# A change to a kernel

A Trainium2 kernel in raw Bass. Each change is traced through the code before it is run; then its result is given, and at the end why.

## The inputs

The reference program's inputs, by name, type and shape:

~~~text
L0_attn_x: float32 [1, 2048, 128]
L0_attn_W_disp: float32 [128, 256]
L0_attn_W_val: float32 [128, 128]
L0_attn_rel_pos_emb: float32 [64, 16]
L0_attn_W_strain: float32 [16, 16]
L0_attn_W_pos: float32 [16, 16]
L0_attn_W_bond: float32 [16, 1]
L0_attn_W_dmg: float32 [16, 16]
L0_attn_b_dmg: float32 [16]
L0_attn_W_dmg_out: float32 [16, 1]
L0_attn_b_dmg_out: float32 [1]
L0_attn_W_cproj: float32 [128, 128]
L0_ffn_m1: float32 [128, 64]
L0_ffn_m2: float32 [64, 8, 64]
L0_ffn_mb: float32 [8, 64]
L0_ffn_w1: float32 [128, 8, 64]
L0_ffn_w2: float32 [64, 8, 128]
L0_ffn_b2: float32 [128]
L1_attn_in_proj_w: float32 [512, 128]
L1_attn_out_proj_w: float32 [128, 256]
L1_attn_conv_w_f: float32 [256, 4]
L1_attn_conv_b_f: float32 [256]
L1_attn_x_proj_w_f: float32 [40, 256]
L1_attn_dt_proj_w_f: float32 [256, 8]
L1_attn_dt_proj_b_f: float32 [256]
L1_attn_A_log_f: float32 [256, 16]
L1_attn_D_f: float32 [256]
L1_attn_conv_w_r: float32 [256, 4]
L1_attn_conv_b_r: float32 [256]
L1_attn_x_proj_w_r: float32 [40, 256]
L1_attn_dt_proj_w_r: float32 [256, 8]
L1_attn_dt_proj_b_r: float32 [256]
L1_attn_A_log_r: float32 [256, 16]
L1_attn_D_r: float32 [256]
L1_ffn_Wg: float32 [128, 128]
L1_ffn_bg: float32 [128]
L1_ffn_We: float32 [8, 128, 128]
L1_ffn_be: float32 [8, 128]
L2_attn_in_proj_w: float32 [384, 128]
L2_attn_in_proj_b: float32 [384]
L2_attn_out_proj_w: float32 [128, 128]
L2_attn_out_proj_b: float32 [128]
L2_attn_Qp_w: float32 [64, 128]
L2_attn_Qp_b: float32 [64]
L2_attn_Kp_w: float32 [64, 128]
L2_attn_Kp_b: float32 [64]
L2_attn_Vp_w: float32 [128, 128]
L2_attn_Vp_b: float32 [128]
L2_attn_lam: float32 []
L2_attn_ff1_w: float32 [512, 128]
L2_attn_ff1_b: float32 [512]
L2_attn_ff2_w: float32 [128, 512]
L2_attn_ff2_b: float32 [128]
L2_attn_ln1_g: float32 [128]
L2_attn_ln1_b: float32 [128]
L2_attn_ln2_g: float32 [128]
L2_attn_ln2_b: float32 [128]
L2_ffn_w1_w: float32 [512, 128]
L2_ffn_w1_s: float32 [512]
L2_ffn_w2_w: float32 [512, 128]
L2_ffn_w2_s: float32 [512]
L2_ffn_h1_w: float32 [512, 512]
L2_ffn_h1_s: float32 [512]
L2_ffn_h2_w: float32 [512, 512]
L2_ffn_h2_s: float32 [512]
L2_ffn_w3_w: float32 [128, 512]
L2_ffn_w3_s: float32 [128]
L3_attn_w_qkv: float32 [384, 128]
L3_attn_w_o: float32 [128, 128]
L3_ffn_w_gate: int32 [384, 128]
L3_ffn_w_up: int32 [384, 128]
L3_ffn_w_down: int32 [128, 384]
~~~

## The kernel

This version passes the check below. Parts that the changes do not touch are left out, as marked.

~~~python
from contextlib import ExitStack
import concourse.bass as bass
from concourse import mybir
P = 128
T = 2048
TB = T // P
C = 128
CH = 512
NCH = T // CH
F32 = mybir.dt.float32
BF16 = mybir.dt.bfloat16
I32 = mybir.dt.int32
# ... lines 13 to 18 left out
        self.eng, self.sem, self.n, self.base = eng, sem, 0, 0
# ... lines 20 to 34 left out
    def sem(self, name):
        return self.ctx.enter_context(self.nc.semaphore(f"{self.tag}_{name}"))
class Shared:
    pass
def setup_shared(nc, ctx, g, x_dram):
# ... lines 40 to 42 left out
    g.ident = r.sb("ident", [P, P])
# ... lines 44 to 47 left out
    g.ps = ctx.enter_context(nc.psum_tensor("ps", [P, 8 * CH], F32))
    g.x_loaded = [r.sem("x_loaded%d" % q) for q in range(NCH)]
    zeroed, ready = r.sem("ident_zeroed"), r.sem("consts_ready")
    with nc.Block() as block:
        @block.sync
        def _(sp):
            rows = x_dram.rearrange("a (b p) c -> p (a b) c", p=P)
            for q in range(NCH):
                sp.dma_start(g.X[:, 4 * q:4 * q + 4, :], rows[:, 4 * q:4 * q + 4, :]).then_inc(g.x_loaded[q], 16)
        @block.gpsimd
        def _(pool):
            pool.memset(g.ident[:, :], 0.0).then_inc(zeroed, 1)
            pool.wait_ge(zeroed, 1)
            pool.affine_select(out=g.ident[:, :], in_=g.ident[:, :], compare_op=ALU.not_equal, fill=1.0,
                               base=0, pattern=[[-1, P]], channel_multiplier=1).then_inc(ready, 1)
        @block.vector
        def _(dve):
            dve.memset(g.ones[:, :], 1.0).then_inc(ready, 1)
            dve.memset(g.eps[:, :], 1.0e-5).then_inc(ready, 1)
def keep_clock(pe, g, at, count):
    for _ in range(count):
        pe.matmul(g.ps[:, at:at + P], g.ident[:, :], g.ident[:, :], start=True, stop=True)
class Statistics:
    def __init__(self, g, sem, bn=None, mv=None):
        self.bn, self.mv = g.bn if bn is None else bn, g.mv if mv is None else mv
        self.sem, self.n = sem, 0
# ... lines 74 to 78 left out
    def gather(self, eng, blocks):
        eng.wait_ge(self.sem, self.n)
        for b in blocks:
            ins = eng.bn_aggr(self.mv[:, b, :], self.bn[:, b, :])
        return ins
def layernorm_transpose(nc, g, tag, load=None, src=None, affine=None, natural=None, transposed=True, known=False):
    src = g.X if src is None else src
    with ExitStack() as ctx:
# ... lines 87 to 94 left out
        steps, var_ready, std_ready = r.sem("steps"), r.sem("var_ready"), r.sem("std_ready")
# ... lines 96 to 99 left out
        with nc.Block() as block:
            @block.sync
            def _(sp):
                if load is not None:
                    n = load(sp, loads)
                    sp.wait_ge(loads, 16 * n)
            @block.vector
            def _(dve):
# ... lines 108 to 116 left out
                dve.nop().then_inc(var_ready, 1)
# ... lines 118 to 129 left out
                if not plain:
# ... lines 131 to 133 left out
                    dve.tensor_tensor(xn[:, :, :], xn[:, :, :], affine[1].unsqueeze(1).broadcast_to([P, TB, C]), ALU.add).then_inc(norm_ready, TB // 2)
# ... lines 135 to 138 left out
            def _(act):
                act.wait_ge(var_ready, 1)
                act.activation(sd[:, :], ve[:, :], ACT.Sqrt).then_inc(std_ready, 1)
                act.wait_ge(scale_ready, 1)
                for b in range(1, TB, 2):
                    act.activation(xn[:, b, :], src[:, b, :], ACT.Identity, bias=nm[:, b:b + 1], scale=rs[:, b:b + 1]).then_inc(norm_act, 1)
                for q in range(0, NCH if transposed else 0, 2):
                    act.wait_ge(tr_ready, q + 1)
                    act.copy(g.hT[:, q * CH:(q + 1) * CH], g.ps[:, q * CH:(q + 1) * CH]).then_inc(ht_ready, 1)
            @block.tensor
            def _(pe):
                if transposed and load is not None and tag != "ln0":
                    keep_clock(pe, g, 7 * CH, 20)
                for b in range(TB if transposed else 0):
                    pe.wait_ge(norm_ready if b % 2 == 0 or affine is not None else norm_act, b // 2 + 1 if affine is None else TB // 2)
                    last = pe.transpose(g.ps[:, b * P:(b + 1) * P], xn[:, b, :], g.ident[:, :])
                    if b % 4 == 3:
                        last.then_inc(tr_ready, 1)
# ... lines 157 to 181 left out
class LayerNorm:
    def __init__(self, nc, g, ctx, tag, load, first_bank, known=False):
        r = Room(nc, ctx, tag)
        self.g, self.load, self.at = g, load, first_bank * CH
# ... lines 186 to 190 left out
        self.steps, self.var_ready, self.std_ready, self.scale_ready = r.sem("steps"), r.sem("var_ready"), r.sem("std_ready"), r.sem("scale_ready")
# ... lines 192 to 209 left out
    def copy(self, eng, fn, q):
        eng.wait_ge(self.turned, q + 1)
        fn(self.g.hT[:, q * CH:(q + 1) * CH], self.g.ps[:, self.at + q * CH:self.at + (q + 1) * CH]).then_inc(self.copied[q % 2], 1)
# ... lines 213 to 222 left out
        step = Steps(dve, self.steps)
# ... lines 224 to 249 left out
def bond_attention(nc, g, I):
# ... lines 251 to 256 left out
    TPG = 8
    TPP = GPP * TPG
# ... lines 259 to 263 left out
    with ExitStack() as ctx:
# ... lines 265 to 281 left out
        with ExitStack() as ctx2:
            r2 = Room(nc, ctx2, "l0w")
# ... lines 284 to 313 left out
            sel, zr, head_mask = r2.sem("mask_steps"), r2.sem("zeroed"), r2.sem("head_mask_ready")
            built, tr_ps, tr_sb = r2.sem("blocks_built"), r2.sem("wd_transposed"), r2.sem("wdT_copied")
            comb, pos_ps = r2.sem("weights_combined"), r2.sem("pos_in_psum")
            ln = LayerNorm(nc, g, ctx2, "ln0", load, 4)
            with nc.Block() as block:
                @block.sync
                def _(sp):
                    ln.sync(sp)
                    sp.wait_ge(zr, 1)
                    for par in range(2):
                        for b in range(4):
                            sp.dma_start(band[par, b], zero[:, :]).then_inc(band_zeroed, 16)
# ... lines 326 to 339 left out
                def _(act):
                    ln.scalar(act)
# ... lines 342 to 358 left out
                def _(dve):
# ... lines 360 to 365 left out
                    def combine():
# ... lines 367 to 372 left out
                        dve.tensor_copy(wposr[:, :, :], wpos[:, :].unsqueeze(1).broadcast_to([BD, HH, BD])).then_inc(built, 1)
# ... lines 374 to 422 left out
        def place(s):
            p, rest = divmod(s, TPP)
            dg, rest = divmod(rest, TPG)
            k, n = divmod(rest, 4)
            return p, p // 2, p % 2, dg, k, n
# ... lines 428 to 431 left out
        with nc.Block() as block:
# ... lines 433 to 558 left out
            def _(dve):
# ... lines 560 to 607 left out
                def normalise(p):
# ... lines 609 to 615 left out
                    dve.tensor_tensor(O[:, :, hf * W:(hf + 1) * W].rearrange("p b (h e) -> p b h e", e=HS), vp[:, :, :, 0:HS],
                                      rs[:, :, :].unsqueeze(3).broadcast_to([P, 4, HH, HS]), ALU.mult).then_inc(o_done, 1)
# ... lines 618 to 665 left out
                def late_normalise(h):
# ... lines 667 to 672 left out
                    dve.tensor_tensor(O[:, bs, W:2 * W].rearrange("p b (h e) -> p b h e", e=HS), vp[:, :, :, 0:HS],
                                      rs[:, bs, :].unsqueeze(3).broadcast_to([P, 2, HH, HS]), ALU.mult).then_inc(o_done, 1)
# ... lines 675 to 703 left out
            def _(pool):
                for s in range(NT):
                    p, q, hf, dg, k, n = place(s)
                    if s % TPG in D_AT:
                        continue
                    out, _, i = slot(s)
                    if s % TPP == 0:
                        pool.wait_ge(atb_ready, p + 1)
                    if i >= NP_:
                        pool.wait_ge(reduced, (i - NP_) // NP_ * TPG + i % NP_ + 1)
                    pool.tensor_tensor(out, window(s), atb[:, p % 2, :].unsqueeze(1).broadcast_to([P, 4, CH]),
                                       ALU.subtract).then_inc(diff_pool, 1)
# ... lines 716 to 783 left out
def masked_ffn(nc, g, I):
# ... lines 785 to 787 left out
    with ExitStack() as ctx:
# ... lines 789 to 796 left out
        def load(sp, s):
# ... lines 798 to 802 left out
            sp.dma_start(b2[:, :], I["L0_ffn_b2"].rearrange("(a c) -> a c", a=1).broadcast_to([P, C])).then_inc(s, 16)
# ... lines 804 to 811 left out
        lr_ps, lr_sb, const, steps = r.sem("lr_in_psum"), r.sem("lr_copied"), r.sem("const_ready"), r.sem("steps")
# ... lines 813 to 815 left out
        with nc.Block() as block:
            @block.gpsimd
            def _(pool):
                pool.iota(pri[:, :], [[-1, D2]], base=D2, channel_multiplier=0, allow_small_or_imprecise_dtypes=True).then_inc(const, 1)
                pool.tensor_tensor(g.X[:, :, :], g.X[:, :, :], b2[:, :].unsqueeze(1).broadcast_to([P, TB, C]), ALU.add).then_inc(xb, 1)
                pool.wait_ge(const, 2)
                for b in range(TB):
                    pool.wait_ge(hot, b + 1)
                    if b >= 2:
                        pool.wait_ge(act_ready, b - 1)
                    pool.tensor_tensor(pr[:, b % 2, :].rearrange("p (x y) -> p x y", x=D1), eq[:, b % 2, :].rearrange("p (x y) -> p x y", x=D1),
                                       pri[:, :].unsqueeze(1).broadcast_to([P, D1, D2]), ALU.mult).then_inc(tied, 1)
# ... lines 828 to 878 left out
            def _(act):
                for q in range(NCH):
                    act.wait_ge(lr_ps, q + 1)
                    act.copy(lr[0:DL, q * CH:(q + 1) * CH], g.ps[0:DL, (4 + q) * CH:(5 + q) * CH]).then_inc(lr_sb, 1)
                for b in range(TB + 1):
                    if b < TB:
# ... lines 885 to 887 left out
                        act.copy(midT[:, b % 2, :], g.ps[:, (4 + b % 2) * CH:(5 + b % 2) * CH]).then_inc(mt, 1)
                    if b:
                        act.wait_ge(yps, b)
                        act.copy(g.X[:, b - 1, :], g.ps[:, (6 + (b - 1) % 2) * CH:(6 + (b - 1) % 2) * CH + C]).then_inc(xad, 1)
            @block.vector
            def _(dve):
                step = Steps(dve, steps)
                dve.memset(lr[DL:DL + 1, :], 1.0).then_inc(const, 1)
                grp = lambda ap: ap.rearrange("p (x y) -> p x y", x=D1)
                def mask(b):
# ... lines 898 to 902 left out
                    ins = dve.tensor_tensor(grp(eq[:, b % 2, :]), lg, mx[:, b % 2, :].unsqueeze(2).broadcast_to([P, D1, D2]), ALU.is_equal)
                    step(ins)
                    dve.nop().then_inc(hot, 1)
                    dve.nop().then_inc(eqd, 1)
                def pick(b):
# ... lines 908 to 910 left out
                    step(dve.tensor_tensor(grp(eq[:, b % 2, :]), p3, px[:, b % 2, :].unsqueeze(2).broadcast_to([P, D1, D2]), ALU.is_equal))
# ... lines 912 to 921 left out
def mamba(nc, g, I):
    DI, NS, KW, R = 256, 16, 4, 8
    HV = DI // P
    DIRS = ("f", "r")
    PADT = KW - 1
    NB = 2 * NS
    with ExitStack() as ctx:
        r = Room(nc, ctx, "l1a")
        win = r.sb("win", [C, 2 * DI])
# ... lines 931 to 936 left out
        Al = r.sb("A", [P, 2, HV, NS])
        Dp = r.sb("D", [P, 2, HV])
        xc = r.sb("xc", [P, 2, HV, T])
        dt = r.sb("dt", [P, 2, HV, T])
        dtx = r.sb("dtx", [P, 2, HV, T])
        U = r.sb("U", [P, HV, T])
        bcd = nc.dram_tensor("l1a_bc", [2, NB, T], F32, kind="Internal").ap()
        def load(sp, s):
# ... lines 945 to 949 left out
            ld(win[:, :], I["L1_attn_in_proj_wT"])
            ld(wout[:, :, :], I["L1_attn_out_proj_wT"].rearrange("(h p) c -> p h c", p=P))
            for i, d in enumerate(DIRS):
# ... lines 953 to 960 left out
                ld(Dp[:, i, :], I[f"L1_attn_D_{d}"].rearrange("(h p) -> p h", p=P))
            return n
        layernorm_transpose(nc, g, "ln2", load)
        TH = T // 2
        NBS = 3
        Bs = r.sb("Bs", [P, NBS, TH])
        b_loaded = [r.sem("b_loaded%d" % k) for k in range(NBS)]
        sz = xc[:, 0, :, :]
        with ExitStack() as ctx1:
            r1 = Room(nc, ctx1, "l1p")
            xi = r1.sb("xi", [P, HV, PADT + T + PADT])
            ef = r1.sb("e", [P, HV, T])
            u = r1.sb("u", [P, HV, T])
            wxT = r1.sb("wxT", [R, 2, HV, P])
            wv = r1.sb("wv", [P, 2, HV, DI])
            bc = [dt[0:NB, 1, 0, :], dt[0:NB, 1, 1, :]]
            e = [ef[:, :, :], xi[:, :, 0:T]]
            xps, xcp, convd, sil = r1.sem("x_in_psum"), r1.sem("x_copied"), r1.sem("conv_done"), r1.sem("silu_done")
            wtr, wtc, wvp, wvc = r1.sem("wx_transposed"), r1.sem("wxT_copied"), r1.sem("wv_in_psum"), r1.sem("wv_copied")
# ... lines 980 to 986 stand in the diff
                @block.sync
                def _(sp):
                    for i in range(2):
                        sp.wait_ge(bccp, i + 1)
                        sp.dma_start(bcd[i], bc[i]).then_inc(stored[i], 16)
                        sp.wait_ge(stored[i], 16)
# ... lines 993 to 998 stand in the diff
                        for q in range(NCH):
                            mm = pe.matmul(g.ps[:, h * T + q * CH:h * T + (q + 1) * CH], win[:, h * P:(h + 1) * P],
                                           g.hT[:, q * CH:(q + 1) * CH], start=True, stop=True)
                        mm.then_inc(xps, 1)
                    pe.wait_ge(xcp, 2)
                    for i in range(2):
                        for k in range(HV):
                            n = HV * i + k
                            mm = pe.transpose(g.ps[0:R, n * P:(n + 1) * P], wx[:, i, k, NB:], g.ident[:, :])
# ... lines 1008 to 1015 left out
                    def v_half(i, h, k):
                        for q in range(NCH):
                            mm = pe.matmul(g.ps[:, v_at(i, h) + q * CH:v_at(i, h) + (q + 1) * CH], wv[:, i, k, h * P:(h + 1) * P],
                                           xc[:, i, k, q * CH:(q + 1) * CH], start=(k == 0), stop=(k == HV - 1))
                        return mm
                    def rows(i):
                        for q in range(NCH):
                            for k in range(HV):
                                mm = pe.matmul(g.ps[0:NB, i * T + q * CH:i * T + (q + 1) * CH], wx[:, i, k, 0:NB], xc[:, i, k, q * CH:(q + 1) * CH],
                                               start=(k == 0), stop=(k == HV - 1))
                        mm.then_inc(bcps, 1)
                    def z_rows(h):
                        for q in range(NCH):
                            mm = pe.matmul(g.ps[:, h * T + q * CH:h * T + (q + 1) * CH], win[:, DI + h * P:DI + (h + 1) * P],
                                           g.hT[:, q * CH:(q + 1) * CH], start=True, stop=True)
                        mm.then_inc(zps, 1)
                    for k in range(HV):
                        pe.wait_ge(sil, k + 1)
# ... lines 1034 to 1039 left out
                    pe.wait_ge(sil, 2 * HV)
# ... lines 1041 to 1055 left out
                def _(act):
                    act.activation(Al[:, :, :, :], Al[:, :, :, :], ACT.Exp).then_inc(aready, 1)
                    for h in range(HV):
                        act.wait_ge(xps, h + 1)
                        act.copy(xi[:, h, PADT:PADT + T], g.ps[:, h * T:(h + 1) * T]).then_inc(xcp, 1)
                    act.wait_ge(wtr, 1)
                    act.copy(wxT[:, :, :, :].rearrange("r i k p -> r (i k p)"), g.ps[0:R, 0:CH]).then_inc(wtc, 1)
                    act.wait_ge(wvp, 1)
                    act.copy(wv[:, :, :, :].rearrange("p i k d -> p (i k d)"), g.ps[:, CH:3 * CH]).then_inc(wvc, 1)
                    def silu(n):
                        act.wait_ge(convd, n + 1)
                        act.activation(xc[:, n // HV, n % HV, :], xc[:, n // HV, n % HV, :], ACT.Silu).then_inc(sil, 1)
                    def copy_rows(i):
                        act.wait_ge(bcps, i + 1)
                        act.copy(bc[i], g.ps[0:NB, i * T:(i + 1) * T]).then_inc(bccp, 1)
                    def split(n):
                        i, h = divmod(n, HV)
# ... lines 1073 to 1078 left out
                    def exps(n):
                        i, h = divmod(n, HV)
                        act.wait_ge(vcp, n + 1)
                        act.activation(e[i][:, h, :], e[i][:, h, :], ACT.Exp, scale=-1.0).then_inc(ed, 1)
                    def logs(n):
                        i, h = divmod(n, HV)
# ... lines 1085 to 1106 left out
                    for h in range(HV):
                        act.wait_ge(zps, h + 1)
                        act.wait_ge(dtd, HV)
                        act.wait_ge(skipd, HV)
                        act.activation(sz[:, h, :], g.ps[:, h * T:(h + 1) * T], ACT.Silu)
                @block.vector
                def _(dve):
                    step = Steps(dve, steps)
# ... lines 1115 to 1118 left out
                    def conv(n):
                        i, h = divmod(n, HV)
                        dve.wait_ge(xcp, h + 1)
                        at = [(k if i == 0 else 2 * PADT - k) for k in range(KW)]
                        step(dve.tensor_scalar(xc[:, i, h, :], xi[:, h, at[0]:at[0] + T], cw[:, i, h, 0:1], cb[:, i, h:h + 1], ALU.mult, ALU.add))
                        for k in range(1, KW):
                            ins = dve.scalar_tensor_tensor(xc[:, i, h, :], xi[:, h, at[k]:at[k] + T], cw[:, i, h, k:k + 1], xc[:, i, h, :],
                                                           ALU.mult, ALU.add)
# ... lines 1127 to 1140 stand in the diff
                        if i:
                            dve.wait_ge(ld_, h + 1)
                        dve.tensor_scalar(u[:, h, :], e[i][:, h, :], 1.0, None, ALU.add).then_inc(ud, 1)
                    def softplus(n):
                        i, h = divmod(n, HV)
                        dve.wait_ge(ud, n + 1)
                        dve.wait_ge(ld_, n + 1)
                        step(dve.scalar_tensor_tensor(u[:, h, :], u[:, h, :], 1.0, e[i][:, h, :], ALU.subtract, ALU.subtract))
                        step(dve.tensor_tensor(dt[:, i, h, :], dt[:, i, h, :], u[:, h, :], ALU.subtract))
                        dve.wait_ge(relud, n + 1)
                        step(dve.tensor_tensor(dt[:, i, h, :], dtx[:, i, h, :], dt[:, i, h, :], ALU.add))
                    def times_x(n):
                        i, h = divmod(n, HV)
# ... lines 1154 to 1161 stand in the diff
                    times_x(0)
                    softplus(1)
                    one_more(2)
                    one_more(3)
                    times_x(1)
                    softplus(2)
# ... lines 1168 to 1170 left out
        NG = 4
        SPG = NS * HV
        M = NG * SPG
        NCS, NDB, NHC = 4, 5, 4
        EVERY, LAG = 3, 2
        with ExitStack() as ctx2:
            r2 = Room(nc, ctx2, "l1s")
            Cs = r2.sb("Cs", [P, NCS, TH])
            db = r2.sb("dBx", [P, NDB, TH])
            hc = r2.sb("hc", [P, NHC, TH])
            state = r2.sb("state", [P, 2, SPG])
            hs = r2.sb("h_for_pool", [P, 2, TH])
# ... lines 1183 to 1189 stand in the diff
                n, h = divmod(rest, HV)
                i, half = ((0, 0), (0, 1), (1, 1), (1, 0))[gr]
                return gr, i, half, n, h
            def hpair(m):
# ... lines 1194 to 1199 stand in the diff
                if m - pool_turns(m):
                    eng.wait_ge(weighed, m - pool_turns(m))
                if pool_turns(m):
                    eng.wait_ge(weighed_pool, pool_turns(m))
            with nc.Block() as block:
                @block.sync
                def _(sp):
                    for k in range(M // HV):
                        gr, i, half, n, h = place(HV * k)
                        at = slice(half * TH, (half + 1) * TH)
                        if k >= NBS:
                            sp.wait_ge(dbd, HV * (k - NBS + 1))
                            sp.dma_start(Bs[:, k % NBS, :], bcd[i, n, at].unsqueeze(0).broadcast_to([P, TH])).then_inc(b_loaded[k % NBS], 16)
                        if k >= NCS:
                            wait_weighed(sp, HV * (k - NCS + 1))
                        sp.dma_start(Cs[:, k % NCS, :], bcd[i, NS + n, at].unsqueeze(0).broadcast_to([P, TH])).then_inc(c_loaded[k % NCS], 16)
                @block.gpsimd
                def _(pool):
                    def spread(m):
                        gr, i, half, n, h = place(m)
                        k = m // HV
                        pool.wait_ge(b_loaded[k % NBS], 16 * (k // NBS + 1))
                        if m >= NDB:
                            pool.wait_ge(scd, m - NDB + 1)
                        pool.tensor_tensor(db[:, m % NDB, :], dtx[:, i, h, half * TH:(half + 1) * TH], Bs[:, k % NBS, :],
                                           ALU.mult).then_inc(dbd, 1)
                    def weigh(m):
                        k = m // HV
                        pool.wait_ge(c_loaded[k % NCS], 16 * (k // NCS + 1))
                        pool.wait_ge(scd, m + 1)
                        if m >= NHC:
                            pool.wait_ge(accd, m - NHC + 1)
                        pool.tensor_tensor(hc[:, m % NHC, :], hs[:, m // EVERY % 2, :], Cs[:, k % NCS, :], ALU.mult).then_inc(weighed_pool, 1)
                    for m in range(M + LAG):
                        if m < M:
                            spread(m)
                        if m >= LAG and on_pool(m - LAG):
                            weigh(m - LAG)
                @block.scalar
# ... lines 1239 to 1263 stand in the diff
                            mm = pe.matmul(g.ps[:, (b + 8) % 16 * C:((b + 8) % 16 + 1) * C], U[:, h, b * P:(b + 1) * P], wout[:, h, :],
                                           start=(h == 0), stop=(h == HV - 1))
                        mm.then_inc(yps, 1)
                    pe.wait_ge(weighed, M - pool_turns(M))
                    pe.wait_ge(weighed_pool, pool_turns(M))
                    pe.wait_ge(gated, HV)
                    for b in range(TB // 2, TB):
                        out(b)
                    pe.wait_ge(gated, 2 * HV)
                    for b in range(TB // 2):
# ... lines 1274 to 1280 stand in the diff
                        first = 0.0 if gr % 2 == 0 else state[:, i, n * HV + h:n * HV + h + 1]
                        dve.wait_ge(dad, m + 1)
                        dve.wait_ge(dbd, m + 1)
                        if gr % 2:
# ... lines 1285 to 1320 stand in the diff
                        dve.tensor_tensor(g.X[:, 4 * q:4 * q + 4, :], g.X[:, 4 * q:4 * q + 4, :],
                                          g.ps[:, o:o + CH].rearrange("p (b c) -> p b c", c=C), ALU.add).then_inc(xad, 1)
def gated_experts(nc, g, I):
    E = 8
    ROUND = 12582912.0
    with ExitStack() as ctx:
        r = Room(nc, ctx, "l1f")
# ... lines 1328 to 1332 left out
        def load(sp, s):
            sp.dma_start(wg[:, :], I["L1_ffn_Wg"]).then_inc(s, 16)
            sp.dma_start(bg[:, :, :], I["L1_ffn_bg"].rearrange("(a b c) -> a b c", a=1, b=1).broadcast_to([1, 4, C])).then_inc(s, 16)
# ... lines 1336 to 1353 left out
        const, steps, lps, expd, hot = r.sem("const_ready"), r.sem("steps"), r.sem("logits_in_psum"), r.sem("exp_done"), r.sem("expert_known")
        otr, ocp, zps, bps, bcp = r.sem("onehot_transposed"), r.sem("onehot_copied"), r.sem("z_in_psum"), r.sem("bias_in_psum"), r.sem("bias_copied")
# ... lines 1356 to 1362 left out
        with nc.Block() as block:
            @block.sync
            def _(sp):
                ln.sync(sp)
            @block.gpsimd
            def _(pool):
                psteps_ = Steps(pool, psteps)
                pool.iota(pri[:, :], [[-1, C]], base=C, channel_multiplier=0, allow_small_or_imprecise_dtypes=True).then_inc(const, 1)
                for b in range(TB):
                    pool.wait_ge(yd, b + 1)
                    pool.wait_ge(bcp, b // 4 + 1)
                    pool.wait_ge(probd, b // 4 + 1)
                    psteps_(pool.tensor_tensor(o[:, b % 2, :], acc[:, b // 4 % 2, b % 4, :], y[:, b % 4, :], ALU.add))
                    psteps_(pool.tensor_scalar(o[:, b % 2, :], o[:, b % 2, :], 0.0, pr[:, b:b + 1], ALU.max, ALU.mult))
                    pool.tensor_tensor(g.X[:, b, :], g.X[:, b, :], o[:, b % 2, :], ALU.add).then_inc(xad, 1)
            @block.tensor
            def _(pe):
# ... lines 1380 to 1391 left out
                def experts(b):
# ... lines 1393 to 1400 left out
                    mm.then_inc(zps, 1)
                def transposes(q):
# ... lines 1403 to 1405 left out
                    for b in range(4):
                        mm = pe.transpose(g.ps[0:E, 2 * CH + b * P:2 * CH + (b + 1) * P], oh[:, 4 * q + b, :], g.ident[:, :])
# ... lines 1408 to 1430 left out
            def _(act):
# ... lines 1432 to 1438 left out
                def onehot_copy(q):
# ... lines 1440 to 1442 left out
                    act.copy(ohT[:, q % 2, :], g.ps[0:E, 2 * CH:3 * CH]).then_inc(ocp, 1)
                def bias_copy(q):
# ... lines 1445 to 1447 left out
                    act.copy(acc[:, q % 2, :, :].rearrange("p b c -> p (b c)"), g.ps[:, 3 * CH:4 * CH]).then_inc(bcp, 1)
                def mask(b):
                    act.wait_ge(zps, b + 1)
# ... lines 1451 to 1463 left out
            def _(dve):
# ... lines 1465 to 1493 left out
                def choose(b):
                    k = b % 2
                    if k == 0:
                        dve.wait_ge(zps, b + 1)
                        dve.tensor_tensor(z[:, 0, :, :], g.ps[:, z_at(b):z_at(b) + 2 * CH].rearrange("p (e f) -> p e f", e=E),
                                          oh[:, b, :].unsqueeze(2).broadcast_to([P, E, C]), ALU.mult).then_inc(zrd[0], 1)
# ... lines 1500 to 1527 left out
def head_prepare(nc, g, ctx, tag, wqkv, bias, q_scale, k_scale, early):
# ... lines 1529 to 1546 left out
    def stack_q(sp, hg, qc, sem, guard=True):
# ... lines 1548 to 1554 left out
    def stack_k(sp, hg, slot, sem, cols=slice(0, T)):
# ... lines 1556 to 1572 left out
    with ExitStack() as ctx1:
        r1 = Room(nc, ctx1, tag + "p")
# ... lines 1575 to 1587 left out
        qps, qcp, steps, split = r1.sem("qk_in_psum"), r1.sem("qk_copied"), r1.sem("steps"), r1.sem("split")
        k_stored, q_stored = [r1.sem("k_stored0"), r1.sem("k_stored1")], [r1.sem("q_stored0"), r1.sem("q_stored1")]
        vps, vcp, onesd, ones_in = r1.sem("v_in_psum"), r1.sem("v_copied"), r1.sem("ones_ready"), r1.sem("ones_stacked")
        squared, selr, nps, kmd = r1.sem("squared"), r1.sem("head_rows"), r1.sem("norms_in_psum"), r1.sem("kmax_done")
        krow, krd, kcol, kcd = r1.sem("kmax_in_row"), r1.sem("kmax_row_ready"), r1.sem("kmax_in_column"), r1.sem("kmax_column_ready")
        und, umd, urow, flagged = r1.sem("guard_done"), r1.sem("guard_max_done"), r1.sem("guard_max_in_row"), r1.sem("flag_ready")
        gsplit, gstored = r1.sem("guard_split"), r1.sem("guard_stored")
        sps, mxd, tr, split2, mst = r1.sem("scores_in_psum"), r1.sem("max_done"), r1.sem("max_transposed"), r1.sem("max_split"), r1.sem("max_stored")
        gstk = r1.sem("group_stacked")
# ... lines 1597 to 1617 left out
        with nc.Block() as block:
            @block.gpsimd
            def _(pool):
                pool.memset(sel[:, :], 1.0).then_inc(selr, 1)
                pool.wait_ge(selr, 1)
                pool.affine_select(out=sel[:, :], in_=sel[:, :], compare_op=ALU.is_ge, fill=0.0, base=0, pattern=[[-HS, 2 * NH]],
                                   channel_multiplier=1).then_inc(selr, 1)
                pool.wait_ge(selr, 2)
                pool.affine_select(out=sel[:, :], in_=sel[:, :], compare_op=ALU.is_ge, fill=0.0, base=HS - 1, pattern=[[HS, 2 * NH]],
                                   channel_multiplier=-1).then_inc(selr, 1)
                pool.memset(onesb[:, :], 1.0).then_inc(onesd, 1)
                pool.memset(Va[:, :, :, HS:HS + 1], 1.0)
            @block.tensor
            def _(pe):
# ... lines 1632 to 1644 left out
                pe.matmul(g.ps[0:1, 0:P], km[:, 0:1], g.ident[:, :], start=True, stop=True).then_inc(krow, 1)
# ... lines 1646 to 1653 left out
                pe.matmul(g.ps[0:1, 0:P], km[:, 2:3], g.ident[:, :], start=True, stop=True).then_inc(urow, 1)
# ... lines 1655 to 1710 left out
            def _(dve):
# ... lines 1712 to 1724 left out
                dve.tensor_copy(kr[:, 1:5, :], kr[:, 0:1, :].broadcast_to([1, NCH, 2 * NH])).then_inc(krd, 1)
# ... lines 1726 to 1741 left out
                else:
                    dve.wait_ge(vps, 1)
                    dve.tensor_tensor(Va[:, :, :, 0:HS], g.ps[:, T:2 * T].rearrange("p (b h e) -> p b h e", b=TB, e=HS),
                                      bias[2].rearrange("p (h e) -> p h e", e=HS).unsqueeze(1).broadcast_to([P, TB, NH, HS]), ALU.add).then_inc(vcp, 1)
# ... lines 1746 to 1763 left out
            def _(sp):
                sp.wait_ge(onesd, 1)
                sp.dma_start(Ks[PR:KR, :, :, :].rearrange("p s h t -> p (s h) t"),
                             onesb[:, :].unsqueeze(1).broadcast_to([3, 2 * 4 * NCH, CH])).then_inc(ones_in, 16)
# ... lines 1768 to 1879 left out
def head_attention(nc, g, tag, wqkv, bias, q_scale, k_scale, out_scale, OT):
    with ExitStack() as ctx:
# ... lines 1882 to 1893 left out
        steps, azero, kept, back = r3.sem("steps"), r3.sem("acc_zeroed"), r3.sem("sums_stored"), [r3.sem("sums_loaded0"), r3.sem("sums_loaded1")]
# ... lines 1895 to 1906 left out
        with nc.Block() as block:
# ... lines 1908 to 1959 left out
            def _(sp):
                hd.stack_first(sp)
                hd.stack_second(sp)
                for seg in range(NSEG):
# ... lines 1964 to 1975 left out
                    sp.dma_start(den[rows, qc, :], sums[hg * 4:hg * 4 + 4, HS:HS + 1, cols].broadcast_to([4, HS, QC])).then_inc(back[seg % 2], 16)
            @block.scalar
            def _(act):
                for m in range(NBLK):
                    seg, kt = divmod(m, ABLK)
                    for j in range(4):
                        turn = act_turn(m, j)
                        act.wait_ge(sps, turn + 1)
                        if j == 0 and m >= 2:
                            s2, k2 = divmod(m - 2, ABLK)
                            act.wait_ge(pvd[1], s2 * TB + k2 + 1 + (k2 > VECTOR_AT))
                        act.activation(pT[:, (4 * m + j) % NPT, :], g.ps[:, slot(turn)], ACT.Exp).then_inc(expd, 1)
# ... lines 1988 to 2029 left out
    at, lo, hi, w, d, st, mv, Z, sd, u, v, ok, cut, need, junk = R.at, R.lo, R.hi, R.w, R.d, R.st, R.mv, R.Z, R.sd, R.u, R.v, R.ok, R.cut, R.need, R.rest
# ... lines 2031 to 2070 left out
        for end, sign in ((lo, 1.0), (hi, -1.0)):
# ... lines 2072 to 2080 left out
def find_rest(dve, step, E, R, found, found_high, kept, drain):
    rest, top, place, drop, cut, need = R.rest, R.top, R.place, R.drop, R.cut, R.need
# ... lines 2083 to 2134 left out
def dual_attention(nc, g, I):
    R, DFF = 64, 512
# ... lines 2137 to 2139 left out
    with ExitStack() as ctx:
# ... lines 2141 to 2146 left out
        with ExitStack() as ctxh:
# ... lines 2148 to 2159 left out
            def load(sp, s):
                sp.dma_start(w[:, :, :].rearrange("c i o -> c (i o)"), I["L2_attn_in_proj_wT"]).then_inc(s, 16)
                sp.dma_start(bqk[:, :], I["L2_attn_in_proj_b"][0:2 * C].rearrange("(i p) -> p i", p=P), allow_slow_non_contiguous=True).then_inc(s, 16)
                sp.dma_start(bv[:, :], I["L2_attn_in_proj_b"][2 * C:3 * C].rearrange("(a c) -> a c", a=1).broadcast_to([P, C])).then_inc(s, 16)
# ... lines 2164 to 2167 left out
                sp.dma_start(lam[:, 0:1], I["L2_attn_lam"].rearrange("(p a) -> p a", a=1).broadcast_to([P, 1]), allow_slow_non_contiguous=True).then_inc(s, 16)
                n = 8
                for i, nm in enumerate(("out_proj_b", "Vp_b", "ff2_b", "ln1_g", "ln1_b", "ln2_g", "ln2_b")):
                    sp.dma_start(rows[:, i, :], I["L2_attn_" + nm].rearrange("(a c) -> a c", a=1).broadcast_to([P, C])).then_inc(s, 16)
# ... lines 2172 to 2181 left out
                def _(dve):
                    dve.tensor_scalar(bqk[:, 0:1], bqk[:, 0:1], QS, None, ALU.mult).then_inc(prep, 1)
                    dve.tensor_scalar(bp[:, 0:1], bp[:, 0:1], R ** -0.5, None, ALU.mult)
                    dve.tensor_scalar(lam[:, 1:2], lam[:, 0:1], -1.0, None, ALU.mult).then_inc(prep, 1)
                    dve.wait_ge(sig, 1)
                    dve.tensor_scalar(rows[:, 0, :], rows[:, 0, :], sc[:, 0:1], None, ALU.mult).then_inc(brow, 1)
                @block.scalar
                def _(act):
                    act.wait_ge(prep, 2)
                    act.activation(sc[:, :], lam[:, :], ACT.Sigmoid).then_inc(sig, 1)
# ... lines 2192 to 2205 left out
            for half in range(2):
                blocks = range(half * HB, (half + 1) * HB)
                with ExitStack() as ctx2:
                    r2 = Room(nc, ctx2, f"l2q{half}")
# ... lines 2210 to 2213 left out
                    qps, vps, vcp = r2.sem("qk_in_psum"), r2.sem("v_in_psum"), r2.sem("v_copied")
                    qcp, kcp = r2.sem("q_and_even_k_copied"), r2.sem("odd_k_copied")
                    sps, hmx, mxd, exd, vst = r2.sem("scores_in_psum"), r2.sem("half_max_done"), r2.sem("max_done"), r2.sem("exp_done"), r2.sem("v_stored")
                    with nc.Block() as block:
                        @block.gpsimd
                        def _(pool):
                            if half == 0:
                                pool.tensor_tensor(dense[:, :, :], dense[:, :, :], rows[:, 0, :].unsqueeze(1).broadcast_to([P, TB, C]), ALU.add)
# ... lines 2222 to 2273 left out
                        def _(dve):
# ... lines 2275 to 2277 left out
                            if half == 0:
                                dve.wait_ge(vps, 1)
                                dve.tensor_tensor(V[:, :, :], g.ps[:, 0:T].rearrange("p (b c) -> p b c", c=C),
                                                  rows[:, 1, :].unsqueeze(1).broadcast_to([P, TB, C]), ALU.add).then_inc(vcp, 1)
# ... lines 2282 to 2290 left out
                        def _(sp):
                            if half == 0:
                                sp.wait_ge(vcp, 1)
                                sp.dma_start(vdram, V[:, :, :]).then_inc(vst, 16)
                                hd.stack_first(sp)
                                sp.wait_ge(vst, 16)
                with ExitStack() as ctx34:
                    r34 = Room(nc, ctx34, f"l2r{half}")
                    S.rest = r34.sb("rest", [P, 2, T])
                    vin = r34.sem("v_loaded")
                    with ExitStack() as ctx3:
                        r3 = Room(nc, ctx3, f"l2x{half}")
                        pT = r3.sb("pT", [P, NPT, QC])
                        S.at, S.lo, S.hi, S.w, S.d = [r3.sb(nm, [P, 2, HB]) for nm in ("at", "lo", "hi", "width", "move")]
# ... lines 2305 to 2307 left out
                        steps, fsteps, gsteps, kept, found = r3.sem("steps"), r3.sem("fast_steps"), r3.sem("general_steps"), r3.sem("rows_kept"), r3.sem("rest_found")
# ... lines 2309 to 2311 left out
                        with nc.Block() as block:
                            @block.tensor
                            def _(pe):
                                head_segments(pe, g, hd, pT, hps, expd, accr, pvd, first, first + HSEG)
                            @block.scalar
                            def _(act):
                                head_exps(act, g, pT, hps, expd, pvd, first, first + HSEG)
                            @block.sync
                            def _(sp):
# ... lines 2321 to 2338 left out
                                sp.dma_start(S.rest[:, 0, :], vdram.rearrange("p b c -> p (b c)")).then_inc(vin, 16)
                                sums_out(3)
                            @block.vector
                            def _(dve):
# ... lines 2343 to 2360 left out
                                with dve.Else():
                                    find_rest(dve, Steps(dve, fsteps), E, S, found, found_high, kept, drain)
                                drain(3)
                            @block.gpsimd
                            def _(pool):
                                pool.wait_ge(flagged, 1)
                                flag = pool.value_load(general[0:1, half:half + 1], min_val=0, max_val=1)
                                with pool.If(flag < 1):
                                    for b in range(HB):
                                        pool.wait_ge(found, b + 1)
                                        pool.tensor_tensor(E[:, b, 0:T // 2], E[:, b, 0:T // 2], S.rest[:, b % 2, 0:T // 2], ALU.subtract).then_inc(kept, 1)
                                        pool.wait_ge(found_high, b + 1)
                                        pool.tensor_tensor(E[:, b, T // 2:T], E[:, b, T // 2:T], S.rest[:, b % 2, T // 2:T], ALU.subtract).then_inc(kept, 1)
                    with ExitStack() as ctx4:
# ... lines 2375 to 2382 left out
                        summed, steps, fin = r4.sem("rows_summed"), r4.sem("steps"), r4.sem("sparse_done")
# ... lines 2384 to 2386 left out
                        with nc.Block() as block:
                            @block.sync
                            def _(sp):
                                if half == 0:
                                    hd.stack_next(sp, HSEG - 1)
                                else:
                                    sp.wait_ge(kept_o, 64 * NSEG)
                                    sp.dma_start(OT[:, :], hd.sums[:, 0:HS, :]).then_inc(oin, 16)
                                    sp.dma_start(den[:, :], hd.sums[:, HS:HS + 1, :].broadcast_to([NH, HS, T])).then_inc(oin, 16)
# ... lines 2396 to 2431 left out
                            def _(act):
                                def sums_copy(q):
                                    act.wait_ge(ops, TB * (q + 1))
                                    act.copy(sT[:, q, :], g.ps[:, (4 + q) * CH:(5 + q) * CH]).then_inc(ocp, 1)
                                for q in range(HQ):
                                    for kt in range(TB):
# ... lines 2438 to 2441 left out
                                        act.copy(pW[:, n % NW, :], g.ps[:, (n % 4) * CH:(n % 4 + 1) * CH]).then_inc(pcp, 1)
# ... lines 2443 to 2492 left out
        with ExitStack() as ctx4:
# ... lines 2494 to 2496 left out
            loaded, steps = r4.sem("ff_loaded"), r4.sem("steps")
# ... lines 2498 to 2505 left out
            with nc.Block() as block:
                @block.sync
                def _(sp):
                    load_ff(sp, loaded)
# ... lines 2510 to 2557 left out
                def _(pool):
                    pool.wait_ge(turned, NCH)
                    pool.tensor_tensor(x1[:, :, :], x1[:, :, :], rows[:, 2, :].unsqueeze(1).broadcast_to([P, TB, C]), ALU.add).then_inc(add, 1)
                    pool.tensor_tensor(g.X[:, :, :], g.X[:, :, :], rows[:, 6, :].unsqueeze(1).broadcast_to([P, TB, C]), ALU.add).then_inc(xb, 1)
                @block.vector
                def _(dve):
                    step = Steps(dve, steps)
                    def copy(q):
                        dve.wait_ge(turned, q + 1)
                        dve.tensor_copy(g.hT[:, q * CH:(q + 1) * CH], g.ps[:, T + q * CH:T + (q + 1) * CH]).then_inc(ht_dve, 1)
# ... lines 2568 to 2603 left out
def ternary_ffn(nc, g, I):
    H = 512
    K = H // P
    with ExitStack() as ctx:
# ... lines 2608 to 2632 left out
        zps, gel = r.sem("hidden_in_psum"), r.sem("gelu_done")
# ... lines 2634 to 2637 left out
            def _(sp):
                ln.sync(sp)
# ... lines 2640 to 2743 left out
            def _(sp):
                ln.sync(sp)
# ... lines 2746 to 2772 left out
            def _(act):
                ln.scalar(act)
                for n in range(N1):
                    act.wait_ge(gps, n + 1)
                    if n >= 2:
                        act.wait_ge(had, n - 1)
                    act.activation(sl[:, n % 2, :], g.ps[:, (n % 2) * CH:(n % 2 + 1) * CH], ACT.Silu).then_inc(sid, 1)
# ... lines 2780 to 2795 left out
    S = T
# ... lines 2797 to 2811 left out
            def _(pe):
                for b in range(TB):
                    pe.matmul(g.ps[:, T + b * P:T + (b + 1) * P], OT[:, b * P:(b + 1) * P], wo[:, :], start=True, stop=True).then_inc(yps, 1)
            @block.vector
            def _(dve):
                for q in range(NCH):
                    dve.wait_ge(yps, 4 * q + 4)
                    dve.tensor_tensor(g.X[:, 4 * q:4 * q + 4, :], g.X[:, 4 * q:4 * q + 4, :],
                                      g.ps[:, T + q * CH:T + (q + 1) * CH].rearrange("p (b c) -> p b c", c=C), ALU.add).then_inc(xad, 1)
# ... lines 2821 to 2826 left out
            def _(sp):
                sp.dma_start(out.rearrange("a (b p) c -> p (a b) c", p=P), g.X[:, :, :]).then_inc(stored, 16)
                sp.wait_ge(stored, 16)
# ... lines 2830 to 2834 left out
        def _(pool):
            pool.sem_clear(range(min(used), max(used) + 1))
def build_program(nc, I, out, layers=LAYERS):
# ... lines 2838 to 2869 left out
    I = {k[3:]: nc.dram_tensor(k, a.shape, mybir.dt.from_np(a.dtype), kind="ExternalInput").ap() for k, a in arrays.items()}
# ... lines 2871 to 2874 left out
~~~

## The check

Each version is built for the chip and then run in the instruction-level simulator with its race detector on. The run must end, and the outputs must be finite and agree with the reference within bounds. A version can fail by a data race, a semaphore race, a deadlock, NaN or inf, wrong values, a read of memory that it has not written, or a refusal by the build. The simulator fills memory that was never written with NaN and refuses most reads of bytes that still belong to an earlier tile.

## Change 1, to the kernel above

~~~diff
--- before.py
+++ after.py
@@ -980,7 +980,7 @@
             bcps, bccp, vps, vcp = r1.sem("bc_in_psum"), r1.sem("bc_copied"), r1.sem("v_in_psum"), r1.sem("v_copied")
             ed, ud, ld_, steps, relud, dtd = r1.sem("exp_done"), r1.sem("u_done"), r1.sem("ln_done"), r1.sem("steps"), r1.sem("relu_done"), r1.sem("dt_done")
             aready, stored = r1.sem("a_exp"), [r1.sem("bc_stored0"), r1.sem("bc_stored1")]
-            skipd, zps = r1.sem("skip_done"), r1.sem("z_in_psum")
+            skipd, zps, diag = r1.sem("skip_done"), r1.sem("z_in_psum"), r1.sem("skip_weights_ready")
             def v_at(i, h):
                 return (h if i == 0 else 1 - h) * T
             with nc.Block() as block:
@@ -993,6 +993,11 @@
                         if i == 0:
                             for k in range(NBS):
                                 sp.dma_start(Bs[:, k, :], bcd[0, k, 0:TH].unsqueeze(0).broadcast_to([P, TH])).then_inc(b_loaded[k], 16)
+                @block.gpsimd
+                def _(pool):
+                    pool.wait_ge(xps, HV)
+                    for h in range(HV):
+                        pool.tensor_tensor(win[:, h * P:(h + 1) * P], g.ident[:, :], Dp[:, 1, h:h + 1].broadcast_to([P, P]), ALU.mult).then_inc(diag, 1)
                 @block.tensor
                 def _(pe):
                     for h in range(HV):
@@ -1127,14 +1132,9 @@
                             if k < KW - 1:
                                 step(ins)
                         ins.then_inc(convd, 1)
-                    def skip(n):
-                        i, h = divmod(n, HV)
-                        dve.wait_ge(sil, n + 1)
-                        if i == 0:
-                            dve.tensor_scalar(U[:, h, :], xc[:, 0, h, :], Dp[:, 0, h:h + 1], None, ALU.mult).then_inc(skipd, 1)
-                        else:
-                            dve.wait_ge(skipd, h + 1)
-                            dve.scalar_tensor_tensor(U[:, h, :], xc[:, 1, h, :], Dp[:, 1, h:h + 1], U[:, h, :], ALU.mult, ALU.add).then_inc(skipd, 1)
+                    def skip(h):
+                        dve.wait_ge(sil, h + 1)
+                        dve.tensor_scalar(U[:, h, :], xc[:, 0, h, :], Dp[:, 0, h:h + 1], None, ALU.mult).then_inc(skipd, 1)
                     def one_more(n):
                         i, h = divmod(n, HV)
                         dve.wait_ge(ed, n + 1)
@@ -1154,8 +1154,8 @@
                         dve.tensor_tensor(dtx[:, i, h, :], dt[:, i, h, :], xc[:, i, h, :], ALU.mult).then_inc(dtd, 1)
                     for n in range(2 * HV):
                         conv(n)
-                    for n in range(2 * HV):
-                        skip(n)
+                    for h in range(HV):
+                        skip(h)
                     one_more(0)
                     one_more(1)
                     softplus(0)
@@ -1183,7 +1183,7 @@
             c_loaded = [r2.sem("c_loaded%d" % k) for k in range(NCS)]
             dad, dbd, scd, saved = r2.sem("dA_done"), r2.sem("dBx_done"), r2.sem("scan_done"), r2.sem("state_saved")
             weighed, weighed_pool = r2.sem("weighed"), r2.sem("weighed_by_pool")
-            accd, y_read, s1 = r2.sem("accumulated"), r2.sem("y_read"), r2.sem("steps")
+            accd, y_read = r2.sem("accumulated"), r2.sem("y_read")
             gated, yps, xad = r2.sem("gated"), r2.sem("y_in_psum"), r2.sem("x_added")
             def place(m):
                 gr, rest = divmod(m, SPG)
@@ -1194,6 +1194,14 @@
                 return g.ps[:, m % 2 * TH:(m % 2 + 1) * TH]
             def on_pool(m):
                 return m % EVERY == EVERY - 1
+            def last_of(m):
+                gr, i, half, n, h = place(m)
+                to = hs[:, m // EVERY % 2, :] if on_pool(m) else hpair(m)
+                end = 0 if i else TH - 1
+                return state[:, i, n * HV + h:n * HV + h + 1], to[:, end:end + 1]
+            def saved_up_to(m):
+                gr, rest = divmod(m, SPG)
+                return (gr + 1) // 2 * SPG + (rest + 1 if gr % 2 == 0 else 0)
             def pool_turns(m):
                 return m // EVERY
             def wait_weighed(eng, m):
@@ -1239,25 +1247,44 @@
                 def _(act):
                     for m in range(M):
                         gr, i, half, n, h = place(m)
+                        if m >= 2 and place(m - 2)[0] % 2 == 0:
+                            act.wait_ge(scd, m - 1)
+                            act.copy(*last_of(m - 2)).then_inc(saved, 1)
                         if m >= 2 and on_pool(m - 2):
                             act.wait_ge(scd, m - 1)
                         elif m >= 2:
                             act.wait_ge(weighed, m - 1 - pool_turns(m - 1))
                         act.activation(hpair(m), dt[:, i, h, half * TH:(half + 1) * TH], ACT.Exp,
                                        scale=Al[:, i, h, n:n + 1]).then_inc(dad, 1)
+                        if m == SPG + 3:
+                            for k in range(HV):
+                                act.wait_ge(accd, SPG - HV + k + 1)
+                                act.copy(U[:, k, 0:TH], g.ps[:, (4 + 2 * k) * CH:(6 + 2 * k) * CH]).then_inc(y_read, 1)
                 @block.tensor
                 def _(pe):
+                    def seed(gr, half, h):
+                        for q in range(2):
+                            at = slice(half * TH + q * CH, half * TH + (q + 1) * CH)
+                            y = g.ps[:, (4 + 2 * h + q) * CH:(5 + 2 * h + q) * CH]
+                            if gr != 2:
+                                pe.matmul(y, g.ident[:, :], U[:, h, at], start=True, stop=False)
+                            if gr >= 2:
+                                pe.matmul(y, win[:, h * P:(h + 1) * P], xc[:, 1, h, at], start=False, stop=False)
                     for m in range(M):
                         gr, i, half, n, h = place(m)
                         if on_pool(m):
                             pe.wait_ge(weighed_pool, pool_turns(m + 1))
                         else:
                             pe.wait_ge(weighed, m + 1 - pool_turns(m + 1))
-                        if n == 0 and gr:
-                            pe.wait_ge(y_read, HV * (gr - 1) + h + 1)
+                        if n == 0:
+                            if gr == 1:
+                                pe.wait_ge(y_read, h + 1)
+                            if gr == 3:
+                                pe.wait_ge(gated, h + 1)
+                            seed(gr, half, h)
                         for q in range(2):
                             mm = pe.matmul(g.ps[:, (4 + 2 * h + q) * CH:(5 + 2 * h + q) * CH], g.ident[:, :],
-                                           hc[:, m % NHC, q * CH:(q + 1) * CH], start=(n == 0), stop=(n == NS - 1))
+                                           hc[:, m % NHC, q * CH:(q + 1) * CH], start=False, stop=(n == NS - 1 and gr != 1))
                         mm.then_inc(accd, 1)
                     def out(b):
                         for h in range(HV):
@@ -1274,7 +1301,6 @@
                         out(b)
                 @block.vector
                 def _(dve):
-                    step = Steps(dve, s1)
                     def scan(m):
                         gr, i, half, n, h = place(m)
                         view = slice(None, None, -1) if i else slice(None)
@@ -1285,36 +1311,30 @@
                             dve.wait_ge(saved, gr // 2 * SPG + m % SPG + 1)
                         if on_pool(m) and m >= 2 * EVERY:
                             dve.wait_ge(weighed_pool, pool_turns(m) - 1)
+                            dve.wait_ge(saved, saved_up_to(m - 2 * EVERY))
                         to = hs[:, m // EVERY % 2, :] if on_pool(m) else hpair(m)
                         dve.tensor_tensor_scan(to[:, view], hpair(m)[:, view], db[:, m % NDB, view], first,
                                                ALU.mult, ALU.add).then_inc(scd, 1)
-                        dve.wait_ge(scd, m + 1)
-                        if gr % 2 == 0:
-                            end = 0 if i else TH - 1
-                            dve.tensor_copy(state[:, i, n * HV + h:n * HV + h + 1], to[:, end:end + 1]).then_inc(saved, 1)
                     def weigh(m):
                         k = m // HV
+                        dve.wait_ge(scd, m + 1)
                         dve.wait_ge(c_loaded[k % NCS], 16 * (k // NCS + 1))
                         if m >= NHC:
                             dve.wait_ge(accd, m - NHC + 1)
                         dve.tensor_tensor(hc[:, m % NHC, :], hpair(m), Cs[:, k % NCS, :], ALU.mult).then_inc(weighed, 1)
-                    def gather(gr):
+                    def gate(gr):
                         _, i, half, _, _ = place(gr * SPG)
                         at = slice(half * TH, (half + 1) * TH)
                         for h in range(HV):
-                            y = g.ps[:, (4 + 2 * h) * CH:(6 + 2 * h) * CH]
                             dve.wait_ge(accd, gr * SPG + SPG - HV + h + 1)
-                            step(dve.tensor_tensor(U[:, h, at], U[:, h, at], y, ALU.add))
-                            dve.nop().then_inc(y_read, 1)
-                            if i:
-                                dve.tensor_tensor(U[:, h, at], U[:, h, at], sz[:, h, at], ALU.mult).then_inc(gated, 1)
+                            dve.tensor_tensor(U[:, h, at], sz[:, h, at], g.ps[:, (4 + 2 * h) * CH:(6 + 2 * h) * CH], ALU.mult).then_inc(gated, 1)
                     for m in range(M):
                         scan(m)
                         if not on_pool(m):
                             weigh(m)
-                        if m % SPG == HV - 1 and m > SPG:
-                            gather(m // SPG - 1)
-                    gather(NG - 1)
+                        if m == 3 * SPG + HV - 1:
+                            gate(2)
+                    gate(3)
                     for q in (2, 3, 0, 1):
                         dve.wait_ge(yps, 4 * ((q + 2) % 4) + 4)
                         o = (q + 2) % 4 * CH
~~~

### Trace

1. Hunks in order.
- Semaphore `diag` is added.
- A GpSimd block in `l1p` waits `xps >= 2` and writes `ident * Dp[:,1,h]` into `win[:, 0:256]`.
- `skip` keeps only direction 0, and its loop shrinks to 2 trips, so `skipd` ends at 2.
- `s1` and the scan block's `step` are removed.
- Helpers `last_of` and `saved_up_to` are added.
- ScalarE takes over the `state` copy (`saved`) and copies banks 4–7 to `U[:, k, 0:TH]` (`y_read`).
- TensorE gains `seed` with new start flags and waits on `y_read` and `gated`.
- VectorE loses the state copy, moves the `scd` wait into `weigh`, gains a `saved` wait, and `gather` becomes `gate`.
Constants: SPG=32, M=128, TH=1024; groups (i, half) are (0,0), (0,1), (1,1), (1,0).

2. Does the GpSimd write to `win` meet a reader? The x matmuls read `win[:, h*P:(h+1)*P]`, with `xps` on the last matmul of each h. The Trainium skill, "TensorE: Matmul & The Clock Gate", states that matmuls complete in program order, so `xps >= 2` covers all eight. `z_rows` reads columns 256–511, which are disjoint. All operands are SBUF fp32. `diag` is never waited on; `seed` reads `win` in a later block, across the boundary that also hands `dt` and `dtx` from `l1p` to the scan block.

3. Is `xc[:,0]` overwritten as `sz` too early? The writer waits `act.wait_ge(skipd, HV)`. Both remaining skips are the readers of `xc[:,0]`, and 2 is now the final count. `xc[:,1]` has no later writer in the printed lines, so the seed sees the silu output. Lines 1168–1170 are left out.

4. Does the arithmetic survive? Group 0 seeds `U` half 0 (D0·xc0) with start=True and adds 16 terms; ScalarE stores that into `U` half 0. Group 1 seeds `U` half 1 with start=True and never stops. Group 2 adds diag(D1)·xc1 and its terms with start=False onto the same banks. Group 3 seeds the stored half 0 with start=True, then adds diag·xc1. Each matmul writes one bank, 4+2h+q, over 128 partitions, so each start clears only its own group's bits. The totals match the old `gather`.

5. Bank 4–7 ordering. ScalarE at m=35 waits `accd >= 31+k`: matmuls for m=30 (h=0) and m=31 (h=1), the last of group 0. TensorE at m=32 waits `y_read >= 1` before reseeding banks 4–5, at m=33 `y_read >= 2` for banks 6–7. `gate(2)` waits `accd >= 95+h`; the seed at m=96+h waits `gated >= h+1`. Group 3's seed reads `U` half 0, written under `y_read`, which TensorE has already waited on. `gate(3)` writes `U` half 0 after `accd >= 127+h`, later than the seeds at m=96, 97. These close.

6. Can the new waits cycle? ScalarE reaching m=35 needs `weighed` for m=33: the wait is `34 - 11 = 23`, and m=0..33 has 23 non-pool turns. `weigh(33)` waits `accd >= 30`, which is group 0 work. GpSimd `spread(35)` precedes `weigh(35)`, and `weigh(32)` on GpSimd needs `accd >= 29`. `weigh(36)` needs `accd >= 33`, which follows `y_read >= 1`, given at m=35 without needing 36. For `gate(2)` after `weigh(97)`: `accd >= 96` needs GpSimd `weigh(95)`, issued after `spread(97)`, which needs `scd >= 93`. `weigh(97)` needs `accd >= 94`. No cycle appears here.

7. Counts of `saved`. Copies occur for m-2 in 0..31 and 64..95, 64 in total. `scan(32)` waits `saved >= 1`, `scan(63)` 32, `scan(96)` 33, `scan(127)` 64, given at ScalarE m=97. `saved_up_to(2)` = 3; for m=35 (gr 1) it is 32; for m=65 it is 32+2 = 34; for m=98 it is 64. At `scan(104)` 64 was posted at m=97. For pool turns the copy of `hs` slot `m//3 % 2` is thus finished before `scan(m+6)` reuses it: `scan(8)` waits `saved >= 3`, the copy of m=2.

8. The copy for non-pool turns reads `hpair(m-2)`, which is `g.ps[:, m % 2 * TH : ...]`, the same banks 0–1 or 2–3 as `hpair(m)`. Trip m=2 on ScalarE:
`act.wait_ge(scd, 1)`;
`act.copy(state[:,0,0:1], ps[:, 1023:1024])`, bank 1;
`act.wait_ge(weighed, 1)`;
`act.activation(hpair(2), ...)`, writing banks 0–1.
On VectorE, trip 0 is `scan(0)`, then `weigh(0)`: `dve.wait_ge(scd, 1)` and `tensor_tensor(hc[:,0,:], hpair(0), Cs...)`, reading `ps[:, 0:1024]`, banks 0–1 on all 128 partitions. What orders ScalarE's read of bank 1 against VectorE's read of bank 1? Both are released by `scd >= 1`. The `weighed` wait stands after the copy, and `weigh` has no wait on `saved`. The Trainium skill, "PSUM — Partial Sum Buffer", states that two different engines on one bank and quadrant at once collide, a ScalarE read against a VectorE read included, with wrong data as the result. In the passing version this read was a VectorE `tensor_copy`, on the same engine as `weigh`. ScalarE arrives at the wait early, after `activation(hpair(1))`, so the overlap is the likely schedule: the two reads are unordered.

9. The pattern repeats. At m=3 the copy reads column 2047, bank 3, against `weigh(1)` reading banks 2–3. At m=66 (copy of m=64, i=1, end=0) it reads column 0, bank 0, against `weigh(64)`. Every non-pool turn of groups 0 and 2 has this pair; pool turns read `hs` in SBUF and are free of it.

10. Same-engine neighbour. At m=2 the copy reads `ps[:,1023]` and the next ScalarE instruction writes it, with no wait on `saved` between; `weighed >= 1` says nothing about the copy. The PSUM page calls the ScalarE queue strict FIFO; on write-after-read inside ScalarE the Trainium skill does not say. No semaphore edge joins the two, so this is a second candidate on the same trip.

11. The removed `dve.wait_ge(scd, m + 1)` in `scan`. After a pool turn, `scan(3)` follows `scan(2)` with no wait; they use different `hpair` halves, `db` slots and outputs. ScalarE overwrites `hpair(2)` at m=4 under `scd >= 3`. The carried `first` is guarded by `saved`. `state` indices differ by i between groups 0 and 2, so writes never repeat. This closes.

12. `out(b)` for b=8..15 writes banks 0–1 after all weighs and `gated >= 2`; b=0..7 write banks 2–3 after `gated >= 4`. ScalarE's last copy (m=97) precedes scans that TensorE's waits cover. Operand legality: each `gate` has one PSUM input, fp32 throughout, 512 columns per matmul.

13. Weighing. Counts, values and progress hold in steps 2–7, 11 and 12. The fault met first is at ScalarE trip m=2: the state copy out of bank 1 is unordered with `weigh(0)` on VectorE on every schedule, and the activation overwrites the copied column with no edge from the copy. The accumulation left open across groups 1 and 2 comes later. The forecast is a data race, reported as a PSUM bank conflict or as the unordered overwrite.

Verdict before the run: it fails with a data race (chance of passing: 17 in 100).

### Result

The version failed with a data race.

~~~text
PsumBankConflict: PSUM bank conflict (core 0): DVE READ(ps) and the earlier Activation READ(ps) both use PSUM bank 1, partitions 0-31, and nothing orders them: the earlier instruction is Activation instruction #408 and engine DVE is only synchronized with Activation instructions through #406.
Prior Instruction I-7386 : ACT TensorCopy wait:S[l1s_scan_done]>=1 out=[dt.float32@l1s_state_set:[[64, 128], [1, 1]]] in=[dt.float32@ps_set+1023:[[4096, 128], [1, 1]]]  update:S[l1s_state_saved]++1
Current Instruction I-8222 : DVE TensorTensor wait:S[l1s_c_loaded0]>=16 out=[dt.float32@l1s_hc_set:[[4096, 128], [1, 1024]]] in=[dt.float32@ps_set:[[4096, 128], [1, 1024]], dt.float32@l1s_Cs_set:[[4096, 128], [1, 1024]]] op=AluOpType.mult  update:S[l1s_weighed]++1
~~~

## Trying a fix

Steps 8 and 9 found it. Activation #408 is the `state` copy from `ps_set+1023`, and the DVE multiply is `weigh(0)`, both on bank 1. A `saved` wait in `weigh` orders each such pair, and through `weighed` also step 10's overwrite.

~~~diff
--- before.py
+++ after.py
@@ -1319,4 +1319,5 @@
                         k = m // HV
                         dve.wait_ge(scd, m + 1)
+                        dve.wait_ge(saved, saved_up_to(m))
                         dve.wait_ge(c_loaded[k % NCS], 16 * (k // NCS + 1))
                         if m >= NHC:
~~~

`weigh(m)` now follows the copy of turn m, and the activation at m + 2 follows `weigh(m)`, so both bank orderings close. The new risk is a cycle. That copy stands before ScalarE's `weighed` wait of trip m + 2, and trip m + 1 needs only turn m - 1, so none appears. In groups 1 and 3 the totals 32 and 64 are reachable. A second fault in the seeds or left-out lines remains possible. Chance of passing: 82 in 100.

The patched version passed the check.

The run confirms that the one `saved` wait in `weigh` is enough in the simulator; the patched version was not run on a chip. It cures the fault, since each shared read of a bank now has a real order, and the change stays whole. It gives up overlap: on turns that VectorE weighs in groups 0 and 2, `weigh(m)` and the scan behind it wait for ScalarE's copy. The order of the two reads could also be supplied on ScalarE, by placing the copy behind its `weighed` wait.

## Why change 1 failed

The rule comes from the Trainium skill, "PSUM — Partial Sum Buffer", and the message agrees with it. Two engines may not access one bank and quadrant at once, read against read included. In the passing kernel the copy was a VectorE `tensor_copy`, on the same engine as `weigh`.

A chip would be harmed whenever the two reads are in that bank at the same time. The same page reports a collision error, status 1004, and mostly wrong data for colliding readers; not run on a chip.

The trace in hindsight. The forecast was right, by the right cause. Step 8 decided it.

Step 3 is false in "Both remaining skips are the readers of `xc[:,0]`". `times_x`, `v_half` and `rows` read it too. The writer's other waits, on `dtd` and `zps`, bear on those, partly through left-out lines.

Step 2 rested on the end of one block ordering the next, which the printed lines do not show, with `diag` unwaited. The patched version keeps this and the open accumulation of step 4, so both stand in the simulator only.

Step 10's second candidate, copy then overwrite, is absent from the patched version: `weigh` waits on `saved`, and the activation waits on `weighed`. Whether it fails alone: not run.

To carry over. When an access to PSUM, a read or a write, moves from one engine to another, list every access by other engines to the same bank and quadrant, reads included, and find the wait that orders each pair. Two instructions on different engines are not ordered with each other by waiting on the same semaphore.
